# A change to a kernel

A Trainium2 kernel in raw Bass. Each change is traced through the code before it is run; then its result is given, and at the end why.

## The inputs

From the reference program:

~~~python
kernel_name = 'mk_metaformer_d1_conv_nchw128_r2_260359'
_drawn_inputs = setup_inputs
def setup_inputs(seed: int=0):
    np.random.seed(seed)
    _w = jnp.asarray
    def _rec_inputs():
        import jax
        import jax.numpy as jnp
        _gk = jax.random.key(seed)
        x = -0.0001636 + 1 * jax.random.normal(jax.random.fold_in(_gk, 1), (16, 64, 112, 112), jnp.float32)
        return x
    x = _rec_inputs()
    def _L0_conv_setup():
        import jax, jax.numpy as jnp
        import numpy as np
        key = jax.random.key(seed)
        k1, k2, k3 = jax.random.split(key, 3)
        B, C, H, W = (16, 64, 112, 112)
        x = jax.random.normal(k1, (B, C, H, W), dtype=jnp.float32)
        fan_in = 2 * 3 * 3
        bound = 1.0 / np.sqrt(fan_in)
        conv_w = jax.random.uniform(k2, (1, 2, 3, 3), jnp.float32, -bound, bound)
        conv_b = jax.random.uniform(k3, (1,), jnp.float32, -bound, bound)
        return {'x': x, 'conv_w': conv_w, 'conv_b': conv_b}
    _L0_conv_all = _L0_conv_setup()
    _L0_conv_in = {k: v for k, v in _L0_conv_all.items() if k in ('conv_w', 'conv_b')}
    del _L0_conv_all
    def _L0_ffn_setup():
        import jax, jax.numpy as jnp
        import numpy as np
        B, N, D, C, E, K = (8, 4096, 64, 64, 8, 2)
        key = jax.random.key(seed)
        k0, k1, k2 = jax.random.split(key, 3)
        x = jax.random.normal(k0, (B, N, D), dtype=jnp.float32)
        router_w = jax.random.normal(k1, (D, E), dtype=jnp.float32) * 0.05
        router_b = jnp.zeros((E,), dtype=jnp.float32)
        expert_w = jax.random.normal(k2, (E, D, C), dtype=jnp.float32) * (1.0 / np.sqrt(D))
        expert_b = jnp.zeros((E, C), dtype=jnp.float32)
        return {'x': x, 'router_w': router_w, 'router_b': router_b, 'expert_w': expert_w, 'expert_b': expert_b}
    _L0_ffn_all = _L0_ffn_setup()
    _L0_ffn_in = {k: v for k, v in _L0_ffn_all.items() if k in ('router_w', 'router_b', 'expert_w', 'expert_b')}
    del _L0_ffn_all
    return {'x': x, 'L0_conv_conv_w': _L0_conv_in['conv_w'], 'L0_conv_conv_b': _L0_conv_in['conv_b'], 'L0_ffn_router_w': _L0_ffn_in['router_w'], 'L0_ffn_router_b': _L0_ffn_in['router_b'], 'L0_ffn_expert_w': _L0_ffn_in['expert_w'], 'L0_ffn_expert_b': _L0_ffn_in['expert_b']}
def setup_inputs(seed=0):
    import zlib
    import numpy as np
    out = dict(_drawn_inputs(seed))
    spreads = {'L0_ffn_router_b': (0.0, 0.1), 'L0_ffn_expert_b': (0.0, 0.1)}
    factors = {}
    for name, (base, spread) in spreads.items():
        noise = np.random.default_rng([zlib.crc32(name.encode()), seed]).standard_normal(out[name].shape)
        drawn = base * np.exp(spread * noise) if base else spread * noise
        out[name] = jnp.asarray(drawn.astype(out[name].dtype))
    for name, factor in factors.items():
        out[name] = (out[name] * factor).astype(out[name].dtype)
    return out
~~~

## The kernel

This version passes the check below. Parts that the changes do not touch are left out, as marked.

~~~python
from contextlib import ExitStack
import numpy as np
import concourse.bass as bass
from concourse import mybir
F32 = mybir.dt.float32
BF16 = mybir.dt.bfloat16
F16 = mybir.dt.float16
ALU = mybir.AluOpType
ACT = mybir.ActivationFunctionType
AX = mybir.AxisListType
B, CH, H, W = 16, 64, 112, 112
E = 8
P = 128
PAIRS = B // 2
ROWS = 8
STEPS = H // ROWS
TOK = ROWS * W
HALF = TOK // 2
GRP = 4
NGRP = ROWS // GRP
KT = E // 2
UNITS = 2 * KT
LN = E + 2
T1N = CH + LN
CC = P + CH + 1
XA = 7
EARLY_LOADS = 4
EARLY = 6
JOIN = 6
QUADS = 4
LAG = 2
QN = 2 * E + 2
SB = 64
QUAD = 32
B_LO = 4
QG, QB_HI, QA, QM = B_LO, B_LO + E, 2 * E, 2 * E + 1
BLOCK, AGAIN = QUAD - QN, QG
D_PAIR = (0, 1, 3, 0, 1, 3)
P_PAIR = 2
ND, NP = 6, 2
D_PLACE = (1, 2, 4, 5, 6, 8)
P_PLACE = (3, 7)
EPS1, EPS2 = 1e-6, 1e-5
BIG = 1e30
ROOT = ("guess", "u_a", "t_a", "q_a", "y_a", "u_b", "w_b")
ROOT_GAIN = 8.0 / 3.0
SQRT_CH = 8.0
R_UNIT = SQRT_CH / ROOT_GAIN
HALF_ROUTER = ("top", "ge", "key", "key_max", "oh1", "dl", "top2", "d", "ge2", "key2", "key_max2", "oh2")
B_LATE = ("ge2_1", "key2_1", "key_max2_1", "oh2_1")
B_DVE = (tuple(n + "1" for n in ROOT) + ("r1", "av", "part_sum", "v2")
         + tuple(n + "2" for n in ROOT) + ("r2", "rho") + tuple(n + "_0" for n in HALF_ROUTER)
         + tuple(n + "_1" for n in HALF_ROUTER if n + "_1" not in B_LATE))
B_POOL = ("lg_0", "bias_0", "lg_1", "bias_1", "m1_0", "m2_0", "qb_0", "qg_0", "m1_1", "m2_1", "qb_1",
          "qg_1")
B_NORM = ("e1", "pool_max", "pool_mean", "am", "e2")
B_ACT = ("sig", "wide_0", "qa_0", "g1_0", "g2_0", "wide2_0", "wide_1", "g1_1", "g2_1", "qa_1", "wide2_1")
GUESS = 0x5F3759DF
def bias_col(e):
    return e if e < B_LO else E + e
def rows_of(b, copy, col):
    base = b * SB + copy * QUAD
    low = col - AGAIN * copy
    return [base + col] + ([base + QN + low] if 0 <= low < BLOCK else [])
def bias_rows(b):
    low = [0 if e < B_LO else 1 for e in range(0, E, B_LO)]
    plain = [rows_of(b, 0, bias_col(e))[0] for e in range(0, E, B_LO)]
    plain += [rows_of(b, c, bias_col(e))[1] for e, c in zip(range(0, E, B_LO), low)]
    return plain, [rows_of(b, 1, bias_col(e))[0] for e in range(0, E, B_LO)]
# ... lines 70 to 90 left out
    g = np.zeros((P, (KT + 2) * P), np.float32)
    for b in range(2):
        for copy in range(2):
            for e in range(E):
                lo = e // 2 * P + e % 2 * CH
                g[rows_of(b, copy, QG + e), lo:lo + CH] = 1.0
        g[rows_of(b, 1, QA), KT * P + b * CH:KT * P + (b + 1) * CH] = 1.0
    g[:, (KT + 1) * P:] = np.eye(P)
    return f, g
def gated_expert_program(nc, x, conv_w, conv_b, router_w, router_b, expert_w, expert_b, const_f, const_g, out):
    xv = x.rearrange("(q b) c h w -> q (b c) (h w)", b=2)
    ov = out.rearrange("(q b) c h w -> q (b c) (h w)", b=2)
    with ExitStack() as ctx:
        def sb(name, shape, dt=F32):
            return ctx.enter_context(nc.sbuf_tensor(name, shape, dt))
        def ps(name, shape, dt=F32):
            return ctx.enter_context(nc.psum_tensor(name, shape, dt))
        def sem(name):
            return ctx.enter_context(nc.semaphore(name))
        cf = sb("cf", [P, CC + 3 * W + E + P + 2])
        cg = sb("cg", [P, (KT + 2) * P], F16)
        gx = sb("gx", [P, UNITS, 2, HALF])
        gx_flat = gx[:, :, :, :].rearrange("p u b t -> p (u b t)")
        centre = cf[:, 0:P]
        centre_one = cf[:, P:P + CH]
        mean_col = cf[:, P + CH:CC]
        shift = [cf[0:W, CC + kw * W:CC + (kw + 1) * W] for kw in range(3)]
        prio_c = CC + 3 * W
        prio_in = cf[0:W, prio_c:prio_c + E]
        bias_c = prio_c + E
        bias_base = cf[:, bias_c:bias_c + P]
        high_sign = cf[:, bias_c + P:bias_c + P + 1]
        low_row = cf[:, bias_c + P + 1:bias_c + P + 2]
        cg_load = gx_flat[:, 0:(KT + 2) * P]
        wst = gx_flat[:, (KT + 2) * P:(KT + 2) * P + KT * CH]
        ident = cg[0:W, (KT + 1) * P:(KT + 1) * P + W]
        rhs1 = sb("rhs1", [P, T1N])
        wr = sb("wr", [P, E])
        wc = sb("wc", [P, KT * CH])
        bh = sb("bh", [P, P], F16)
        bw = sb("bw", [P, P], F16)
        cwb = sb("cwb", [W, 18])
        cb = sb("cb", [W, 1])
        prio = sb("prio", [W, E], BF16)
        brb = sb("brb", [W, E])
        band = sb("band", [W, 6, W])
        powers = sb("powers", [W, 3])
        ones = sb("ones", [P, 1])
        xa = sb("xa", [P, XA, TOK])
        xct = sb("xct", [W, 2, 2 * ROWS, CH])
        sq = sb("sq", [W, 2 * ROWS, CH])
        early_l = sb("early_l", [W, EARLY * ROWS, 2, LN])
        early_s = sb("early_s", [W, 2, EARLY * ROWS * 2])
        logit_mean = sb("logit_mean", [W, H, 2, LN])
        stats = sb("stats", [W, 2, 2 * H])
        pooled = sb("pooled", [W, 2, 2, H + 2])
        r1 = sb("r1", [W, 2 * H])
        sig = sb("sig", [W, 2 * H])
        avm = sb("avm", [W, 2, 2 * H])
        av, am = avm[:, 0, :], avm[:, 1, :]
        e = sb("e", [W, 2 * H])
        p = sb("p", [W, 2 * H])
        u = sb("u", [W, 2 * H])
        gap = sb("gap", [W, 2 * H])
        rhos = sb("rhos", [W, 2, 2 * H])
        top = sb("top", [W, 2 * H])
        top2 = sb("top2", [W, 2 * H])
        part_sum, r2, v2 = gap, gap, top2
        key_max = sb("key_max", [W, 2 * H], BF16)
        g1 = sb("g1", [W, 2 * H])
        g2 = sb("g2", [W, 2 * H])
        lg = sb("lg", [W, 2 * H, E])
        band_part = lg[:, :, :].rearrange("w n e -> w (n e)")[:, 0:W]
        dl = sb("dl", [W, 2 * H, E])
        key = sb("key", [W, 2 * H, E], BF16)
        oh1 = sb("oh1", [W, 2 * H, E], BF16)
        ge = sb("ge", [W, 2 * H, E], BF16)
        oh2 = sb("oh2", [W, 2 * H, E], BF16)
        q = sb("q", [W, H, 2 * QN])
        parts = sb("parts", [W, 2, ROWS, 2 * SB], F16)
        s = sb("s", [P, 2, TOK], F16)
        gs = sb("gs", [P, NP, 2, HALF])
        xd = sb("xd", [P, 2, 2, TOK])
        xc = sb("xc", [P, 2, TOK])
        a1s = sb("a1s", [P, 2, TOK])
        tt = sb("tt", [P, 2, TOK])
        ot = sb("ot", [P, 2, TOK])
        gb = ps("gb", [P, 4, 512])
        moe = ps("moe", [P, 2, 512])
        tm = ps("tm", [P, 2, 512])
        conv_out = tm[0:W, 0, 0:2 * H]
        turn_out = tm[:, 1, :].bitcast(F16)
        ld_first = sem("ld_first")
        ld_const = sem("ld_const")
        ld_bias = sem("ld_bias")
        setup_pe = sem("setup_pe")
        setup_dve = sem("setup_dve")
        setup_pool = sem("setup_pool")
        setup_ones = sem("setup_ones")
        ld_xa = [sem(f"ld_xa{i}") for i in range(XA)]
        ld_xd = [sem(f"ld_xd{i}") for i in range(2)]
        ld_xc = [sem(f"ld_xc{i}") for i in range(2)]
        stored = [sem(f"stored{i}") for i in range(2)]
        centred = sem("centred")
        centred_out = sem("centred_out")
        squared = sem("squared")
        maxed = sem("maxed")
        summed = sem("summed")
        joined = sem("joined")
        b_act = sem("b_act")
        b_dve = sem("b_dve")
        b_late = sem("b_late")
        b_pool = sem("b_pool")
        b_norm = sem("b_norm")
        pool_squared = sem("pool_squared")
        convolved = sem("convolved")
        part1 = sem("part1")
        rest1 = sem("rest1")
        turned = sem("turned")
        s_ready = sem("s_ready")
        spread_d = sem("spread_d")
        spread_p = sem("spread_p")
        gate_out = sem("gate_out")
        scaled_d = sem("scaled_d")
        scaled_p = sem("scaled_p")
        a1_spread = sem("a1_spread")
        a1_out = sem("a1_out")
        scaled_x = sem("scaled_x")
        mixed = sem("mixed")
        final = sem("final")
        FIRST_LOADS, LOADS, BIAS_LOADS = 3 * 16, 5 * 16, 12 * 16
        POOL_SETUP = 5 + 1 + 6 * 5 + 1 + 4
        def at(r, first, per, n):
            return (r - first) * per + n
        def due(count):
            return count > 0
        def a_at(r, per_step, step, n):
            if r >= PAIRS:
                return PAIRS * STEPS * per_step
            return at(r, 0, per_step * STEPS, per_step * step + n)
        def b_at(r, per_round, n):
            return at(r, 1, per_round, n)
        def c_at(r, per_step, v, n):
            return at(r, 2, per_step * STEPS, per_step * v + n)
        def slot_at(r, v, add):
            return at(r, 2, add * STEPS // 2, add * (v // 2 + 1))
        def on(r, v):
            return 0 <= (r - 2) * STEPS + v < PAIRS * STEPS
        JOINS = 2
        b_sem = {B_DVE: b_dve, B_LATE: b_late, B_NORM: b_norm, B_POOL: b_pool, B_ACT: b_act}
        def squared_at(r, step, n):
            if r == 0:
                return step * QUADS // NGRP + min(n, QUADS // NGRP)
            steps = min(r, PAIRS) * STEPS + (step if r < PAIRS else 0)
            return QUADS * steps - STEPS * QUADS // NGRP + (n if r < PAIRS else 0)
        def summed_at(r, step, g):
            if r == 0:
                return NGRP * step + g + 1
            return NGRP * STEPS + step + (step + 1) // 2 + 1 + (1 - step % 2 if g == 1 else 0)
        def b_done(eng, r, ops, name):
            if due(count := b_at(r, len(ops), ops.index(name) + 1)):
                eng.wait_ge(b_sem[ops], count)
        ROOT_END = {1: "t_a1", 2: "y_a1", 3: "r1", 6: "v2", 7: "t_a2", 8: "y_a2", 9: "rho"}
        HALF_END = {12: "top_0", 13: "ge_0", 14: "key_max_0", 15: "oh1_0", 16: "dl_0", 17: "d_0", 18: "ge2_0",
                    19: "key2_0", 20: "key_max2_0", 21: "oh2_0", 22: "top_1", 23: "ge_1", 24: "key_max_1",
                    25: "oh1_1", 26: "dl_1", 27: "d_1"}
        LATE_END = {0: "ge2_1", 4: "key_max2_1", 5: "oh2_1"}
        def vector_place(eng, r, place):
            if r <= PAIRS and place in ROOT_END:
                b_done(eng, r, B_DVE, ROOT_END[place])
            if place in HALF_END and (r == PAIRS or place == 15) and r <= PAIRS:
                b_done(eng, r, B_DVE, HALF_END[place])
            if PAIRS <= r <= PAIRS + 1 and place in LATE_END:
                b_done(eng, r - 1, B_LATE, LATE_END[place])
        def centre_pairs(r):
            early = [moe, gb[:, 0:2, :], gb[:, 2:4, :], tm]
            return [tm] if r >= 2 else early[0:4 - r]
        def centre_pair(r, step, g):
            pairs = centre_pairs(r)
            pair = pairs[(NGRP * step + g) % len(pairs)]
            return pair[0:W, :, 0:GRP * T1N].rearrange("w b (j n) -> w b j n", j=GRP)
        def read_out(eng, r, step, g):
            if due(count := a_at(r, NGRP, step, g)):
                eng.wait_ge(centred_out, count)
        def logits_at(step):
            return (early_l, step * ROWS) if step < EARLY else (logit_mean, step * ROWS)
        def stats_at(step):
            n = step % STEPS
            return (early_s if n < EARLY else stats), 2 * ROWS * n
        def quadrants(v):
            return parts[:, v % 2, :, :].rearrange("w j (i k) -> w (j i) k", k=QUAD) \
                .rearrange("w (t c) k -> w t c k", c=2)
        def high_again(v):
            high = parts[:, v % 2, :, :]
            return bass.AP(high.tensor, high.offset,
                           [high.ap[0], [2 * QUAD, 2 * ROWS], [QUAD + AGAIN, 2], [1, BLOCK]])
        def q_blocks(v, stride, n):
            rows = q[:, v * ROWS:(v + 1) * ROWS, :]
            return bass.AP(rows.tensor, rows.offset, [rows.ap[0], [QN, 2 * ROWS], [stride, 2], [1, n]])
        p_int, e_int = p[:, :].bitcast(mybir.dt.int32), e[:, :].bitcast(mybir.dt.int32)
        q_tokens = q[:, :, :].rearrange("w h (b k) -> w (h b) k", b=2)
        by_image = "w (h b) -> w b h"
        first, second = slice(0, H), slice(H, 2 * H)
        def wide(t, rows=slice(0, 2 * H)):
            return t[:, rows].unsqueeze(2).to_broadcast([W, rows.stop - rows.start, E])
        prios = prio[:, :].unsqueeze(1).to_broadcast([W, H, E])
        block = ctx.enter_context(nc.Block())
        @block.sync
        def _(sp):
            def load_a(pair, step):
                src = xv[bass.ds(pair, 1), :, step * TOK:(step + 1) * TOK].rearrange("a p t -> p (a t)")
                sp.dma_start(xa[:, step % XA, :], src).then_inc(ld_xa[step % XA], 16)
            def load_xd(r, pairs, v):
                if due(count := c_at(r, ND, v - 2, ND)):
                    sp.wait_ge(scaled_d, count)
                pair = pairs[2] if v >= 0 else pairs[3]
                cols = slice((v % STEPS) * TOK, (v % STEPS + 1) * TOK)
                for b in range(2):
                    src = xv[bass.ds(pair, 1), b * CH:(b + 1) * CH, cols].rearrange("a p t -> p (a t)")
                    for half in range(2):
                        sp.dma_start(xd[half * CH:(half + 1) * CH, v % 2, b, :], src).then_inc(ld_xd[v % 2], 16)
            def load_xc(r, pairs, v):
                if due(count := c_at(r, NP, v - 2, NP)):
                    sp.wait_ge(scaled_p, count)
                pair = pairs[2] if v >= 0 else pairs[3]
                src = xv[bass.ds(pair, 1), :, (v % STEPS) * TOK:(v % STEPS + 1) * TOK].rearrange("a p t -> p (a t)")
                sp.dma_start(xc[:, v % 2, :], src).then_inc(ld_xc[v % 2], 16)
            def store(r, pairs, v):
                if due(count := c_at(r, 2, v, 2)):
                    sp.wait_ge(final, count)
                pair = pairs[2] if v >= 0 else pairs[3]
                dst = ov[bass.ds(pair, 1), :, (v % STEPS) * TOK:(v % STEPS + 1) * TOK].rearrange("a p t -> p (a t)")
                sp.dma_start(dst, ot[:, v % 2, :]).then_inc(stored[v % 2], 16)
            def loads_a(r, pair, steps):
                for step in steps:
                    if due(count := a_at(r, NGRP, step - XA + 1, 0)):
                        sp.wait_ge(centred, count)
                    load_a(pair, step)
            def body(r, A, steps=STEPS):
                pairs = [r - n for n in range(4)]
                lead = XA - 1 if r < 2 else 2
                for step in range(steps):
                    v = step - LAG
                    if A:
                        begin = (EARLY_LOADS if r == 0 else 0) if step == 0 else step + lead
                        loads_a(r, pairs[0], range(begin, min(step + lead + 1, STEPS)))
                    if on(r, v + 1):
                        load_xc(r, pairs, v + 1)
                        load_xd(r, pairs, v + 1)
                    if on(r, v - 1):
                        store(r, pairs, v - 1)
            sp.dma_start(cf[:, :], const_f).then_inc(ld_first, 16)
            load_a(0, 0)
            sp.dma_start(wr[0:CH, :], router_w).then_inc(ld_first, 16)
            sp.dma_start(wr[CH:P, :], router_w).then_inc(ld_first, 16)
            for step in range(1, EARLY_LOADS):
                load_a(0, step)
            for dst, src in (
                (cg_load, const_g),
                (wst.rearrange("p (k c) -> p k c", k=KT), expert_w.rearrange("(k e) d c -> (e d) k c", e=2)),
                (cwb[:, :], conv_w.rearrange("o c h w -> o (c h w)").to_broadcast([W, 18])),
                (cb[:, :], conv_b.rearrange("(o n) -> o n", o=1).to_broadcast([W, 1])),
                (brb[:, :], router_b.rearrange("(o n) -> o n", o=1).to_broadcast([W, E])),
            ):
                sp.dma_start(dst, src).then_inc(ld_const, 16)
            sp.wait_ge(ld_first, FIRST_LOADS)
            for b in range(2):
                col = bias_c + b * CH
                for n, row in enumerate(sum(bias_rows(b), [])):
                    e = n % 2 * B_LO
                    sp.dma_start(cf[row:row + B_LO, col:col + CH], expert_b[e:e + B_LO, :]).then_inc(ld_bias, 16)
            body(0, True)
            body(1, True)
            body(2, True)
            for r in range(3, PAIRS):
                body(r, True)
            body(PAIRS, False)
            body(PAIRS + 1, False)
            body(PAIRS + 2, False, LAG + 1)
            for sl in range(2):
                sp.wait_ge(stored[sl], 16 * PAIRS * STEPS // 2)
        @block.tensor
        def _(pe):
            pe.wait_ge(ld_first, FIRST_LOADS)
            pe.matmul(gb[:, 1, 0:E], centre, wr[:, :], start=True, stop=True)
            pe.matmul(gb[:, 2, 0:1], centre, mean_col, start=True, stop=True).then_inc(setup_pe, 1)
            pe.wait_ge(setup_dve, 1)
            def centre_rows(r, step, g):
                if g == 0:
                    if due(count := at(r, 0, STEPS // XA * 16, (step // XA + 1) * 16)):
                        pe.wait_ge(ld_xa[step % XA], count)
                read_out(pe, r, step, g + 1 - len(centre_pairs(r)))
                v = step - LAG
                if on(r, v + 1) and g == 0:
                    if due(count := c_at(r, 1, v + 1, 1)):
                        pe.wait_ge(s_ready, count)
                if on(r, v + 1) and g == 1:
                    if due(count := c_at(r, 1, v + 1, 1)):
                        pe.wait_ge(a1_out, count)
                if step == 2 and g == 1 and r >= 2:
                    b_done(pe, r, B_ACT, "sig")
                pair = centre_pair(r, step, g)
                for j in range(GRP):
                    row = g * GRP + j
                    for b in range(2):
                        chans = slice(b * CH, (b + 1) * CH)
                        last = pe.matmul(pair[:, b, j, :],
                                         xa[chans, step % XA, row * W:(row + 1) * W], rhs1[chans, :],
                                         start=True, stop=True)
                last.then_inc(centred, 1)
            def turn(r, step, v):
                if due(count := c_at(r, 1, v, 1)):
                    pe.wait_ge(rest1, count)
                read_out(pe, r, step, 0)
                if due(count := c_at(r, 1, v - 1, 1)):
                    pe.wait_ge(a1_out, count)
                for j in range(ROWS):
                    for b in range(2):
                        last = pe.transpose(turn_out[b * SB:(b + 1) * SB, j * W:(j + 1) * W],
                                            parts[:, v % 2, j, b * SB:(b + 1) * SB], ident)
                last.then_inc(turned, 1)
            def spread(v, k, c, slot):
                for b in range(2):
                    rows = slice(b * SB + slot * QUAD, b * SB + (slot + 1) * QUAD)
                    last = pe.matmul(gb[:, 2 * slot + b, 0:HALF], cg[rows, k * P:(k + 1) * P],
                                     s[rows, v % 2, c * HALF:(c + 1) * HALF], start=True, stop=True)
                return last
            def spread_for_dve(r, v, i):
                if i == 0:
                    if due(count := c_at(r, NP, v, 1)):
                        pe.wait_ge(gate_out, count)
                elif i == 3:
                    if due(count := c_at(r, NP, v, 2)):
                        pe.wait_ge(gate_out, count)
                else:
                    before = {1: 0, 2: 2, 4: 3, 5: 5}[i]
                    if due(count := c_at(r, ND, v, before)):
                        pe.wait_ge(scaled_d, count)
                spread(v, D_PAIR[i], i // 3, 1 if i in (0, 3) else 0).then_inc(spread_d, 1)
            def spread_for_pool(r, v, j):
                if j == 0:
                    if due(count := c_at(r, 1, v, 1)):
                        pe.wait_ge(s_ready, count)
                    if due(count := c_at(r, ND, v - 1, 4)):
                        pe.wait_ge(scaled_d, count)
                else:
                    if due(count := c_at(r, ND, v, 1)):
                        pe.wait_ge(scaled_d, count)
                spread(v, P_PAIR, j, 1).then_inc(spread_p, 1)
            def spread_a1(r, step, v, A, Bp):
                if due(count := c_at(r, 1, v, 1)):
                    pe.wait_ge(s_ready, count)
                if A:
                    read_out(pe, r, step, 1)
                if Bp and step == 2:
                    b_done(pe, r, B_ACT, "sig")
                for c in range(2):
# ... lines 448 to 452 left out
            def biases(r, v, c):
                if due(count := c_at(r, 2, v - 1, c + 1)):
                    pe.wait_ge(final, count)
                for b in range(2):
                    pe.matmul(moe[b * CH:(b + 1) * CH, c, 0:HALF], bw[:, b * CH:(b + 1) * CH],
                              s[:, v % 2, c * HALF:(c + 1) * HALF],
                              start=True, stop=False, skip_group_check=True)
            def experts(u, k, c):
                for b in range(2):
                    last = pe.matmul(moe[b * CH:(b + 1) * CH, c, 0:HALF], wc[:, k * CH:(k + 1) * CH],
                                     gx[:, u, b, :], start=False, stop=(k == KT - 1), skip_group_check=True)
                last.then_inc(mixed, 1)
            def experts_of_dve(r, v, i):
                if due(count := c_at(r, ND, v, i + 1)):
                    pe.wait_ge(scaled_d, count)
                experts(i, D_PAIR[i], i // 3)
            def experts_of_pool(r, v, j):
                if due(count := c_at(r, NP, v, j + 1)):
                    pe.wait_ge(scaled_p, count)
                experts(ND + j, P_PAIR, j)
# ... lines 473 to 485 left out
            def expert_weights():
                pe.wait_ge(ld_const, LOADS)
                read_out(pe, 1, 0, 0)
                pe.matmul(tm[:, 1, 0:KT * CH], centre, wst, start=True, stop=True).then_inc(setup_pe, 1)
            def early_body(r, Bp):
                for step in range(STEPS):
                    for g in range(NGRP):
                        centre_rows(r, step, g)
                    if Bp and step == 2:
                        pe.wait_ge(setup_pool, POOL_SETUP)
                        convolve(r, False)
                        expert_weights()
            def body(r, A, Bp, steps=STEPS):
                for step in range(steps):
                    v = step - LAG
                    cur, ahead = on(r, v), on(r, v + 1)
                    if not (A or Bp) and on(r, v - 1):
                        experts_of_dve(r, v - 1, 5)
                    if cur:
                        spread_for_dve(r, v, 1)
                        spread_for_pool(r, v, 1)
                    if (A or Bp) and on(r, v - 1):
                        experts_of_dve(r, v - 1, 5)
                    if ahead:
# ... lines 510 to 521 left out
                    if cur:
                        if not (A or Bp):
                            experts_of_dve(r, v, 2)
                        spread_for_dve(r, v, 4)
                    if ahead:
                        spread_for_pool(r, v + 1, 0)
                    if Bp and step == 2:
                        convolve(r, A)
                    if (A or Bp) and cur:
                        experts_of_dve(r, v, 2)
                    if ahead:
# ... lines 533 to 555 left out
        def _(dve):
# ... lines 557 to 563 left out
            def channel_max(r, step, g):
                if due(count := a_at(r, NGRP, step, g + 1)):
                    dve.wait_ge(centred_out, count)
                to, lo = stats_at(step)
                if step == 0 and g == 0:
                    if due(count := at(r, 0, JOINS, 0)):
                        dve.wait_ge(joined, count)
                cols = slice(2 * GRP * g, 2 * GRP * (g + 1))
                dve.tensor_reduce(to[:, 0, lo + cols.start:lo + cols.stop], xct[:, step % 2, cols, :], AX.X, ALU.max) \
                   .then_inc(maxed, 1)
            def channel_sum(r, step, g):
                if r == 0 and g == 1:
                    dve.wait_ge(pool_squared, step + 1)
                else:
                    dve.wait_ge(squared, squared_at(r, step, 2 * (g + 1)))
                to, lo = stats_at(step)
                cols = slice(2 * GRP * g, 2 * GRP * (g + 1))
                dve.tensor_reduce(to[:, 1, lo + cols.start:lo + cols.stop], sq[:, cols, :], AX.X, ALU.add) \
                   .then_inc(summed, 1)
# ... lines 583 to 605 left out
            def own(r, name):
                b_done(dve, r, B_DVE, name)
            def largest(to, of, rows):
                return dve.tensor_reduce(to[:, rows], of[:, rows, :], AX.X, ALU.max)
            def at_top(of, t, rows):
                return dve.tensor_tensor(ge[:, rows, :], of[:, rows, :], wide(t, rows), ALU.is_ge)
            def tie_key(r, h, rows):
                own(r, f"ge_{h}")
                dve.tensor_tensor(key[:, rows, :], ge[:, rows, :], prios, ALU.mult).then_inc(b_dve, 1)
            def first_of_ties(r, h, rows):
                own(r, f"key_{h}")
                largest(key_max, key, rows).then_inc(b_dve, 1)
            def second_tie_key(r, h, rows, group):
                b_done(dve, r, group, f"ge2_{h}")
                dve.tensor_tensor(key[:, rows, :], ge[:, rows, :], prios, ALU.mult).then_inc(b_sem[group], 1)
            def second_of_ties(r, h, rows, group):
                b_done(dve, r, group, f"key2_{h}")
                largest(key_max, key, rows).then_inc(b_sem[group], 1)
            def first_expert(r, h, rows):
                b_done(dve, r, B_ACT, f"wide_{h}")
                dve.tensor_tensor(oh1[:, rows, :], prios, ge[:, rows, :], ALU.is_equal).then_inc(b_dve, 1)
            def logits_left(r, h, rows):
                own(r, f"oh1_{h}")
                dve.scalar_tensor_tensor(out=dl[:, rows, :], in0=oh1[:, rows, :], scalar=-BIG, in1=lg[:, rows, :],
                                         op0=ALU.mult, op1=ALU.add).then_inc(b_dve, 1)
            def second_logit(r, h, rows):
                own(r, f"dl_{h}")
                largest(top2, dl, rows).then_inc(b_dve, 1)
                own(r, f"top2_{h}")
                dve.tensor_tensor(gap[:, rows], top2[:, rows], top[:, rows], ALU.subtract).then_inc(b_dve, 1)
            def second_at_top(r, h, rows, group):
                own(r, f"top2_{h}")
                at_top(dl, top2, rows).then_inc(b_sem[group], 1)
            def second_expert(r, h, rows, group):
                b_done(dve, r, B_ACT, f"wide2_{h}")
                dve.tensor_tensor(oh2[:, rows, :], prios, ge[:, rows, :], ALU.is_equal).then_inc(b_sem[group], 1)
# ... lines 642 to 666 left out
            def late_router(r, place):
                if place == 0:
                    second_at_top(r, 1, second, B_LATE)
                elif place == 4:
                    second_tie_key(r, 1, second, B_LATE)
                    second_of_ties(r, 1, second, B_LATE)
                elif place == 5:
                    second_expert(r, 1, second, B_LATE)
            def root_guess(r, n):
                b_done(dve, r, B_NORM, f"e{n}")
                dve.tensor_scalar(p_int, e_int, -0.5, float(GUESS), ALU.mult, ALU.add).then_inc(b_dve, 1)
            def square_times_e(r, n, before, tag, scalar):
                own(r, before)
                dve.tensor_tensor(u[:, :], p[:, :], p[:, :], ALU.mult).then_inc(b_dve, 1)
                own(r, f"u_{tag}{n}")
                dve.scalar_tensor_tensor(out=u[:, :], in0=u[:, :], scalar=scalar, in1=e[:, :],
                                         op0=ALU.mult, op1=ALU.mult).then_inc(b_dve, 1)
            def third_order(r, n):
                own(r, f"t_a{n}")
                dve.scalar_tensor_tensor(out=u[:, :], in0=u[:, :], scalar=-10.0 / 3.0, in1=u[:, :],
                                         op0=ALU.add, op1=ALU.mult).then_inc(b_dve, 1)
                own(r, f"q_a{n}")
                dve.scalar_tensor_tensor(out=p[:, :], in0=u[:, :], scalar=5.0, in1=p[:, :],
                                         op0=ALU.add, op1=ALU.mult).then_inc(b_dve, 1)
            def second_order(r, n, to):
                square_times_e(r, n, f"y_a{n}", "b", -0.5 / ROOT_GAIN ** 2)
                own(r, f"w_b{n}")
                dve.scalar_tensor_tensor(out=to[:, :], in0=u[:, :], scalar=1.5, in1=p[:, :],
                                         op0=ALU.add, op1=ALU.mult).then_inc(b_dve, 1)
# ... lines 696 to 707 left out
            def scale(r):
                own(r, "r2")
                if due(count := b_at(r - 1, len(B_POOL), 0)):
                    dve.wait_ge(b_pool, count)
                dve.scalar_tensor_tensor(out=rhos[:, r % 2, :], in0=av, scalar=1.0, in1=r2[:, :],
                                         op0=ALU.add, op1=ALU.mult).then_inc(b_dve, 1)
# ... lines 714 to 736 left out
            def early_body(r, Bp):
                for step in range(STEPS):
                    channel_max(r, step, 0)
                    if step > 0 and (not Bp or step % 2 == 1):
                        channel_sum(r, step - 1, 1)
                    if step == 0 and Bp:
                        channel_sum(r - 1, STEPS - 1, 1)
                    if Bp:
                        gate(r, step, False)
                    if Bp and step == 4:
                        dve.wait_ge(setup_pe, 2)
                        dve.tensor_scalar(wc[:, :], tm[:, 1, 0:KT * CH], R_UNIT, None, ALU.mult).then_inc(setup_dve, 1)
# ... lines 749 to 791 left out
        def _(act):
# ... lines 793 to 795 left out
            def centred_to_sbuf(r, step, g):
                if g == 0:
                    if due(count := a_at(r, NGRP, step - 1, 0)):
                        act.wait_ge(maxed, count)
                    if due(count := squared_at(r, step - 1, 0)):
                        act.wait_ge(squared, count)
                    if r == 0 and step > 1 or r == 1 and step < 2:
                        act.wait_ge(pool_squared, r * STEPS + step - 1)
                    if step == 0:
                        if due(count := at(r, 0, JOINS, 0)):
                            act.wait_ge(joined, count)
                    if step in (EARLY, STEPS // 2) and r > 0:
                        b_done(act, r, B_POOL, "lg_0" if step == EARLY else "lg_1")
                if due(count := a_at(r, NGRP, step, g + 1)):
# ... lines 810 to 817 left out
            def square(r, step, quad):
                if quad % 2 == 0:
                    if due(count := a_at(r, NGRP, step, quad // 2 + 1)):
                        act.wait_ge(centred_out, count)
                    if due(count := squared_at(r, step, quad - 2)):
                        act.wait_ge(squared, count)
                    if r == 1 or r == 2 and step == 0:
                        act.wait_ge(summed, summed_at(r, step - 1, quad // 2) if step > 0 else
                                    summed_at(r - 1, STEPS - 1, quad // 2))
# ... lines 827 to 831 left out
            def square_group(r, step, g):
                act.wait_ge(centred_out, a_at(r, NGRP, step, g + 1))
                if r > 0 or step > 0:
                    act.wait_ge(summed, summed_at(r, step - 1, g) if step > 0 else summed_at(r - 1, STEPS - 1, g))
                if step > 0:
                    act.wait_ge(squared, squared_at(r, step - 1, 2 * (g + 1)))
                cols = slice(2 * GRP * g, 2 * GRP * (g + 1))
                act.activation(sq[:, cols, :], xct[:, step % 2, cols, :], ACT.Square).then_inc(squared, 2)
            def part_one(r, v):
                if due(count := c_at(r, 1, v - 2, 1)):
                    act.wait_ge(turned, count)
                if v in (0, STEPS // 2):
                    h = 2 * v // STEPS
                    if due(count := b_at(r, len(B_POOL), B_POOL.index(f"qg_{h}") + 1 - len(B_POOL))):
                        act.wait_ge(b_pool, count)
                    if due(count := b_at(r, len(B_ACT), B_ACT.index(f"qa_{h}") + 1 - len(B_ACT))):
                        act.wait_ge(b_act, count)
                act.activation(quadrants(v)[:, :, :, 0:QN], q_blocks(v, 0, QN), ACT.Copy).then_inc(part1, 1)
            def turned_to_sbuf(r, v):
                if due(count := c_at(r, 1, v, 1)):
                    act.wait_ge(turned, count)
                if due(count := c_at(r, UNITS, v - 2, 7)):
                    act.wait_ge(mixed, count)
                act.activation(s[:, v % 2, :], turn_out[:, 0:TOK], ACT.Copy).then_inc(s_ready, 1)
            def gate_to_sbuf(r, v, j):
                if due(count := c_at(r, NP, v, j + 1)):
                    act.wait_ge(spread_p, count)
                if due(count := c_at(r, NP, v - 1, j + 1)):
                    act.wait_ge(scaled_p, count)
                act.activation(gs[:, j, :, :], gb[:, 2:4, 0:HALF], ACT.Copy).then_inc(gate_out, 1)
            def a1_to_sbuf(r, v):
                if due(count := c_at(r, 1, v, 1)):
                    act.wait_ge(a1_spread, count)
                if due(count := c_at(r, 1, v - 2, 1)):
                    act.wait_ge(scaled_x, count)
                act.activation(a1s[:, v % 2, :].rearrange("p (c t) -> p c t", c=2), tm[:, :, 0:HALF], ACT.Identity,
                               bias=ones[:, :], scale=1.0).then_inc(a1_out, 1)
# ... lines 869 to 880 left out
            def gate_of_conv(r):
                if due(count := b_at(r, 1, 1)):
                    act.wait_ge(convolved, count)
                act.activation(sig[:, :].rearrange(by_image, b=2), conv_out.rearrange("w (b h) -> w b h", b=2),
                               ACT.Sigmoid, bias=cb[:, :], scale=1.0).then_inc(b_act, 1)
            def affine_to_q(r, h):
                rows = (first, second)[h]
                if due(count := c_at(r, 1, (h + 1) * STEPS // 2, 0)):
                    act.wait_ge(rest1, count)
                b_done(act, r, B_NORM, "am")
                act.activation(q_tokens[:, rows, QA:QA + 2], avm[:, :, rows].rearrange("w k n -> w n k"), ACT.Copy) \
                   .then_inc(b_act, 1)
            def widen(r, h, again):
                rows = (first, second)[h]
                b_done(act, r, B_LATE if again and h == 1 else B_DVE, f"key_max{again}_{h}")
                act.activation(ge[:, rows, :], wide(key_max, rows), ACT.Copy).then_inc(b_act, 1)
            def gates(r, h):
                rows = (first, second)[h]
                b_done(act, r, B_DVE, f"d_{h}")
                act.activation(g1[:, rows], gap[:, rows], ACT.Sigmoid, scale=-1.0).then_inc(b_act, 1)
                act.activation(g2[:, rows], gap[:, rows], ACT.Sigmoid, scale=1.0).then_inc(b_act, 1)
            def router(r, step):
                if step == 7:
                    widen(r, 0, "")
                elif step == 9:
                    gates(r, 0)
                elif step == 10:
                    widen(r, 0, "2")
                elif step == 12:
                    widen(r, 1, "")
            def late_router(r, step):
                if step == 0:
                    gates(r, 1)
                elif step == 2:
                    widen(r, 1, "2")
            def first_body():
                for step in range(STEPS):
                    centred_to_sbuf(0, step, 0)
                    square_group(0, step, 0)
                    centred_to_sbuf(0, step, 1)
                    if step == JOIN:
                        join_early(0)
# ... lines 923 to 939 left out
            def body(r, A, Bp, steps=STEPS, tail=True):
                for step in range(steps):
# ... lines 942 to 951 left out
                    if Bp:
                        router(r, step)
                    if A and step > 0:
                        square(r, step - 1, 3)
                    if step == 0 and 2 < r <= PAIRS:
                        square(r - 1, STEPS - 1, 3)
                    if A:
                        centred_to_sbuf(r, step, 0)
                        square(r, step, 0)
                    if ahead:
                        gate_to_sbuf(r, v + 1, 0)
                    if Bp and step == 2:
                        gate_of_conv(r)
                    if ahead:
                        a1_to_sbuf(r, v + 1)
                    if A:
                        square(r, step, 1)
                    if Bp and step == 8:
                        affine_to_q(r, 0)
                    if tail and step == 0:
                        affine_to_q(r - 1, 1)
                    if A and step == JOIN:
                        join_early(r)
                    if A:
# ... lines 976 to 979 left out
            second_body(1)
            body(2, True, True)
            for r in range(3, PAIRS):
                body(r, True, True)
            body(PAIRS, False, True)
            body(PAIRS + 1, False, False)
            body(PAIRS + 2, False, False, LAG + 1, False)
        @block.gpsimd
        def _(pool):
            done = [0]
            def link(ins):
                done[0] += 1
                ins.then_inc(setup_pool, 1)
                pool.wait_ge(setup_pool, done[0])
            link(pool.memset(pooled[:, :, :, :], 0.0))
            link(pool.memset(parts[:, :, :, :], 0.0))
            link(pool.memset(powers[:, 0:1], CH * EPS1))
            link(pool.memset(powers[:, 1:2], CH * EPS2))
            link(pool.memset(powers[:, 2:3], -0.5))
            def square_group(step):
                pool.wait_ge(centred_out, a_at(0, NGRP, step, 2))
                if step > 0:
                    pool.wait_ge(summed, summed_at(0, step - 1, 1))
                cols = slice(2 * GRP, 4 * GRP)
                pool.tensor_tensor(sq[:, cols, :], xct[:, step % 2, cols, :], xct[:, step % 2, cols, :], ALU.mult) \
                    .then_inc(pool_squared, 1)
            def setup_of_band(n):
                for kw in range(3):
                    weight = cwb[:, 3 * n + kw:3 * n + kw + 1].to_broadcast([W, W])
                    link(pool.tensor_tensor(band[:, n, :] if kw == 0 else band_part, shift[kw], weight, ALU.mult))
                    if kw > 0:
                        link(pool.tensor_tensor(band[:, n, :], band[:, n, :], band_part, ALU.add))
            def setup_of_biases():
                link(pool.tensor_copy(bh[:, :], bias_base))
                link(pool.tensor_tensor(bias_base, bias_base, low_row.to_broadcast([P, P]), ALU.mult))
                link(pool.tensor_tensor(bh[:, :], bh[:, :], high_sign.to_broadcast([P, P]), ALU.mult))
                link(pool.tensor_tensor(bw[:, :], bias_base, bh[:, :], ALU.add))
            pool.wait_ge(ld_first, FIRST_LOADS)
            for step in range(STEPS):
                square_group(step)
                if step == 1:
                    pool.wait_ge(ld_const, LOADS)
                    link(pool.tensor_copy(prio[:, :], prio_in))
                elif 2 <= step < 8:
                    setup_of_band(step - 2)
                elif step == 8:
                    link(pool.tensor_copy(cg[:, :], cg_load))
                elif step == 9:
                    pool.wait_ge(ld_bias, BIAS_LOADS)
                    setup_of_biases()
            def scale_unit(r, v, j):
                if j == 0:
                    if due(count := slot_at(r, v, 64)):
                        pool.wait_ge(ld_xd[v % 2], count)
                if due(count := c_at(r, NP, v, j + 1)):
                    pool.wait_ge(gate_out, count)
                if due(count := c_at(r, UNITS, v - 1, P_PLACE[j])):
                    pool.wait_ge(mixed, count)
                pool.tensor_tensor(gx[:, ND + j, :, :], gs[:, j, :, :],
                                   xd[:, v % 2, :, j * HALF:(j + 1) * HALF], ALU.mult).then_inc(scaled_p, 1)
            def rest_one(r, v):
                if due(count := c_at(r, 1, v, 1)):
                    pool.wait_ge(part1, count)
                pool.tensor_tensor(quadrants(v)[:, :, :, QN:QUAD], q_blocks(v, AGAIN, BLOCK), high_again(v),
                                   ALU.subtract).then_inc(rest1, 1)
            def scale_x(r, v):
                sl = v % 2
                if due(count := slot_at(r, v, 16)):
                    pool.wait_ge(ld_xc[sl], count)
                if due(count := c_at(r, 1, v, 1)):
                    pool.wait_ge(a1_out, count)
                if due(count := c_at(r, 2, v - 2, 2)):
                    pool.wait_ge(final, count)
                pool.tensor_tensor(tt[:, sl, :], xc[:, sl, :], a1s[:, sl, :], ALU.mult).then_inc(scaled_x, 1)
            def own(r, name):
                b_done(pool, r, B_POOL, name)
            def bias_cols(rows):
                cols = q_tokens[:, rows, 0:QA]
                return bass.AP(cols.tensor, cols.offset, [cols.ap[0], [QN, H], [QB_HI, 2], [1, B_LO]])
            def halves(t, rows):
                return t[:, rows, :].rearrange("w n (i e) -> w n i e", i=2)
            def logits_scaled(r, h):
                rows = (first, second)[h]
                if h == 0:
                    b_done(pool, r, B_DVE, "rho")
                    if due(count := b_at(r, len(B_POOL), 0)):
                        pool.wait_ge(b_pool, count)
                    if due(count := at(r, 0, JOINS, 0)):
                        pool.wait_ge(joined, count)
                pool.tensor_tensor(lg[:, rows, :].rearrange("w (h b) e -> w h b e", b=2),
                                   logit_mean[:, h * H // 2:(h + 1) * H // 2, :, 0:E],
                                   rhos[:, r % 2, rows].rearrange("w (h b) -> w h b", b=2).unsqueeze(3)
                                   .to_broadcast([W, H // 2, 2, E]), ALU.mult).then_inc(b_pool, 1)
            def logits_biased(r, h):
                rows = (first, second)[h]
                own(r, f"lg_{h}")
                pool.tensor_tensor(lg[:, rows, :], lg[:, rows, :],
                                   brb[:, :].unsqueeze(1).to_broadcast([W, H, E]), ALU.add).then_inc(b_pool, 1)
            def first_gates(r, h):
                rows = (first, second)[h]
                b_done(pool, r, B_DVE, f"dl_{h}")
                b_done(pool, r, B_ACT, f"g1_{h}")
                pool.tensor_tensor(lg[:, rows, :], oh1[:, rows, :], wide(g1, rows), ALU.mult).then_inc(b_pool, 1)
            def second_gates(r, h):
                rows = (first, second)[h]
                b_done(pool, r, (B_DVE, B_LATE)[h], f"oh2_{h}")
                b_done(pool, r, B_ACT, f"g2_{h}")
                pool.tensor_tensor(dl[:, rows, :], oh2[:, rows, :], wide(g2, rows), ALU.mult).then_inc(b_pool, 1)
            def summed_gates(r, h):
                rows = (first, second)[h]
                own(r, f"m2_{h}")
                if due(count := c_at(r, 1, (h + 1) * STEPS // 2, 0)):
                    pool.wait_ge(part1, count)
                    pool.wait_ge(rest1, count)
                pool.tensor_tensor(bias_cols(rows), halves(lg, rows), halves(dl, rows), ALU.add).then_inc(b_pool, 1)
            def scaled_gates(r, h):
                rows = (first, second)[h]
                own(r, f"qb_{h}")
                rho = rhos[:, r % 2, rows].unsqueeze(2).unsqueeze(3).to_broadcast([W, H, 2, B_LO])
                pool.tensor_tensor(q_tokens[:, rows, QG:QG + E].rearrange("w n (i e) -> w n i e", i=2),
                                   bias_cols(rows), rho, ALU.mult).then_inc(b_pool, 1)
            def root_of(r, n, of):
                if n == 1:
                    pool.wait_ge(squared, squared_at(r, 0, 0))
                    if r <= 2:
                        pool.wait_ge(summed, summed_at(r - 1, STEPS - 1, 1))
                    if due(count := at(r, 0, JOINS, 0)):
                        pool.wait_ge(joined, count)
                    if due(count := b_at(r, len(B_DVE), 0)):
                        pool.wait_ge(b_dve, count)
                else:
                    b_done(pool, r, B_DVE, "v2")
                pool.tensor_tensor(e[:, :], of, powers[:, n - 1:n].to_broadcast([W, 2 * H]), ALU.add) \
                    .then_inc(b_norm, 1)
            def to_pool(r):
                b_done(pool, r, B_DVE, "r1")
                if due(count := a_at(r, NGRP, 0, 0)):
                    pool.wait_ge(maxed, count)
                if due(count := at(r, 0, JOINS, 0)):
                    pool.wait_ge(joined, count)
                if due(count := b_at(r, 1, 0)):
                    pool.wait_ge(convolved, count)
                pool.tensor_tensor(pooled[:, 0, :, 1:H + 1], stats[:, 0, :].rearrange(by_image, b=2),
                                   r1[:, :].rearrange(by_image, b=2), ALU.mult).then_inc(b_norm, 1)
                pool.tensor_tensor(pooled[:, 1, :, 1:H + 1], logit_mean[:, :, :, E + 1].rearrange("w h b -> w b h"),
                                   r1[:, :].rearrange(by_image, b=2), ALU.mult).then_inc(b_norm, 1)
            def affine_of_mean(r):
                b_done(pool, r, B_DVE, "av")
                pool.tensor_tensor(am.rearrange("w (h b) -> w h b", b=2), av.rearrange("w (h b) -> w h b", b=2),
                                   logit_mean[:, :, :, E], ALU.mult).then_inc(b_norm, 1)
            def router(r, step):
                if step == 0:
                    root_of(r, 1, stats[:, 1, :])
                elif step == 3:
                    affine_of_mean(r)
                    root_of(r, 2, v2[:, :])
                elif step == 5:
                    logits_scaled(r, 0)
                    logits_biased(r, 0)
                elif step == 6:
                    logits_scaled(r, 1)
                elif step == 9:
                    first_gates(r, 0)
                elif step == 11:
                    second_gates(r, 0)
                elif step == 12:
                    summed_gates(r, 0)
                elif step == 13:
                    scaled_gates(r, 0)
            def router_late(r, step):
                if step == 7:
                    logits_biased(r, 1)
            def router_tail(r, step):
                if step == 0:
                    first_gates(r, 1)
                elif step == 2:
                    second_gates(r, 1)
                elif step == 4:
                    summed_gates(r, 1)
                    scaled_gates(r, 1)
            def early_body(r):
                for step in range(STEPS):
                    router(r, step)
                    router_late(r, step)
                    if step == 1:
                        to_pool(r)
            def body(r, Bp, steps=STEPS, tail=True):
                for step in range(steps):
                    v = step - LAG
                    cur, ahead, parting = on(r, v), on(r, v + 1), on(r, v + 2)
                    if cur:
                        vector_place(pool, r, 2 * step)
                        scale_unit(r, v, 1)
                    if parting:
                        rest_one(r, v + 2)
                    if Bp:
                        router(r, step)
                    if ahead:
                        vector_place(pool, r, 2 * step + 1)
                    if tail:
                        router_tail(r - 1, step)
                    if Bp:
                        router_late(r, step)
                    if ahead:
                        scale_unit(r, v + 1, 0)
                        scale_x(r, v + 1)
                    if Bp and step == 1:
                        to_pool(r)
            early_body(1)
            body(2, True)
            for r in range(3, PAIRS):
                body(r, True)
            body(PAIRS, True)
            body(PAIRS + 1, False)
            body(PAIRS + 2, False, LAG + 1, False)
_INS = ['x', 'L0_conv_conv_w', 'L0_conv_conv_b', 'L0_ffn_router_w', 'L0_ffn_router_b', 'L0_ffn_expert_w',
        'L0_ffn_expert_b']
_OUT = ((B, CH, H, W), 'float32')
def kernel(**inputs):
    import concourse.bacc as _bacc
    from concourse.bass_utils import run_bass_kernel_spmd as _run
    nc = _bacc.Bacc("TRN2", target_bir_lowering=False, num_devices=1)
    arrays, args = {}, []
    named = [(name, np.ascontiguousarray(inputs[name])) for name in _INS]
    named += list(zip(("const_f", "const_g"), constant_arrays()))
    for name, a in named:
        arrays[f"in_{name}_dram"] = a
        args.append(nc.dram_tensor(f"in_{name}_dram", a.shape, mybir.dt.from_np(a.dtype), kind="ExternalInput").ap())
    args.append(nc.dram_tensor("out_0_dram", _OUT[0], mybir.dt.from_np(np.dtype(_OUT[1])), kind="ExternalOutput").ap())
    gated_expert_program(nc, *args)
    r = _run(nc, [arrays], core_ids=[0])
    return r.results[0]["out_0_dram"]
~~~

## The check

Each version is built for the chip and then run in the instruction-level simulator with its race detector on. The run must end, and the outputs must be finite and agree with the reference within bounds. A version can fail by a data race, a semaphore race, a deadlock, NaN or inf, wrong values, a read of memory that it has not written, or a refusal by the build. The simulator fills memory that was never written with NaN and refuses most reads of bytes that still belong to an earlier tile.

## Change 1, to the kernel above

~~~diff
--- before.py
+++ after.py
@@ -258,7 +258,7 @@
         def vector_place(eng, r, place):
             if r <= PAIRS and place in ROOT_END:
                 b_done(eng, r, B_DVE, ROOT_END[place])
-            if place in HALF_END and (r == PAIRS or place == 15) and r <= PAIRS:
+            if place in HALF_END and (r == PAIRS or place in (15, 19)) and r <= PAIRS:
                 b_done(eng, r, B_DVE, HALF_END[place])
             if PAIRS <= r <= PAIRS + 1 and place in LATE_END:
                 b_done(eng, r - 1, B_LATE, LATE_END[place])
@@ -1147,7 +1147,7 @@
                 elif step == 13:
                     scaled_gates(r, 0)
             def router_late(r, step):
-                if step == 7:
+                if step == 9:
                     logits_biased(r, 1)
             def router_tail(r, step):
                 if step == 0:
~~~

### Trace

1. Hunk by hunk.
- `vector_place`: the tuple `(15, 19)` makes place 19 wait on `HALF_END[19]` = `key2_0` (semaphore `b_dve`) in every round up to PAIRS, not only when r == PAIRS.
- `router_late`: `logits_biased(r, 1)` moves from Pool step 7 to step 9. It touches `lg[:, second]`, `brb` and `b_pool`.

2. Can the place 19 wait stop Pool for ever? Pool's `body` calls `vector_place(pool, r, 2 * step + 1)`, so place 19 falls in step 9 when `ahead`. In step 9, v = 7, and `scale_unit(r, 7, 1)` is issued before it; `scale_unit(r, 8, 0)` comes after. The Vector queue reaches `key2_0` after `ge2_0` and `top2_0`. Those lean on `dl_0`, `oh1_0` and ACT's `wide_0`. On Pool they need only `bias_0`, from step 5. The ACT gate copy for v = 8, j = 0 needs `scaled_p` of v = 7, j = 0, issued in Pool step 8. The printed lines show no cycle. `half_router`, `gate` and the order inside the Vector body are left out, so a Vector unit ahead of `key2_0` cannot be fully checked. The round r = PAIRS already takes this wait, although that round has other neighbours.

3. What order do Pool's `b_pool` increments now take? `B_POOL` is unchanged: lg_0 = 1, bias_0 = 2, lg_1 = 3, bias_1 = 4, m1_0 = 5, m2_0 = 6, m1_1... up to 12 per round. Before the change, step 5 gave 1 and 2, step 6 gave 3, step 7 gave bias_1 = 4, and step 9 gave `first_gates(r, 0)` = 5.

Now in step 9 of `early_body(1)` the lines are `router(r, step)` and then `router_late(r, step)`. In `body`, too, `router` precedes `router_late`. So `first_gates(r, 0)` (m1_0) raises `b_pool` to 4 and `logits_biased(r, 1)` raises it to 5. The two names have changed places, but the tuple has not.

4. Do Pool's own waits survive? `logits_biased(r, 1)` waits for `lg_1` = 3, which is correct. `summed_gates(r, 0)` waits for `m2_0` = 6, which is still the sixth. m1_0 writes `lg[:, first]` and bias_1 writes `lg[:, second]`, so these two are disjoint. ACT in `centred_to_sbuf` waits for `lg_0` and `lg_1` (1 and 3), both unmoved. Within Pool this closes.

5. Who reads the biased second half? The Vector chain for h = 1: `top_1`, `ge_1` and `logits_left`, which has `in1=lg[:, rows, :]`. The line that takes `top` is inside `half_router`, left out. Pool's completion of the biased logits is signalled by `b_pool` alone, and a wait by name through `b_done(dve, r, B_POOL, "bias_1")` means `b_at(r, 12, 4)`. For r = 1 that is 4; for r = 2 it is 16. After the change that value arrives with m1_0, while bias_1 may not have started.

6. Could another chain order bias_1 before `top_1`? For r = 2, Pool's `scale_unit(r, 8, 0)` follows bias_1 in step 9. ACT `gate_to_sbuf(r, 9, 0)` waits on its `scaled_p`, PE `spread_for_dve(r, 9, 0)` waits on `gate_out`, and Vector's unit for v = 9 comes around places 20 to 21. `top_1` sits at place 22 by `HALF_END`. So in later rounds this chain may well hide the mistake.

7. Does that chain exist in round 1? `on(1, v)` is `0 <= -14 + v`, which is false for v up to 13. Pool's `early_body(1)` issues no `scale_unit` and calls no `vector_place`. After step 9 it issues only m2_0, qb_0 and qg_0, in steps 11 to 13. The Vector path to `top_1` goes through `oh2_0`, then ACT's `wide2_0`, `key_max2_0` and `key2_0`, none of which waits on Pool beyond bias_0. ACT's Pool waits in round 1 are `pool_squared` for step < 2 and `b_pool` at 1 and 3. Nothing printed covers bias_1.

8. Result in round 1: with `b_pool` at 4, Pool is free to be adding `brb` into `lg[:, second]` while Vector reduces and later subtracts from the same bytes. The Trainium skill's overview says engines run independently and synchronise only through semaphores, and that unsynced access to the same memory is a hazard. The new place 19 wait makes Pool wait for Vector, the opposite direction, and is absent from `early_body`.

9. Weighing: the surest fault is the exchange of counts 4 and 5 on `b_pool`, first met in round 1 as a Pool write against a Vector read of `lg[:, second]`. The counts come from one engine in a fixed order, so the wait itself is deterministic and this is not a semaphore race. Wrong values would need an actual late finish, whereas the missing order exists on every schedule. A hang from place 19 is less likely. The uncertainty is the hidden wait line in `half_router`. The forecast is a data race.

Verdict before the run: it fails with a data race (chance of passing: 8 in 100).

### Result

The version failed with a data race.

~~~text
RaceCondition: Single-core race (core 0)
READ(lg) without proper synchronization with prior op WRITE(lg) which is Pool instruction #70, but this READ is only synchronized with Pool instructions through #69.
Prior Instruction I-21479 :  PL TensorTensor wait:S[b_pool]>=3 out=[dt.float32@lg_set+896:[[1792, 112], [1, 896]]] in=[dt.float32@lg_set+896:[[1792, 112], [1, 896]], dt.float32@brb_set:[[8, 112], [0, 112], [1, 8]]] op=AluOpType.add  update:S[b_pool]++1
Current Instruction I-12881 : DVE TensorReduce wait:S[b_pool]>=4 out=[dt.float32@top_set+112:[[224, 112], [1, 112]]] in=[dt.float32@lg_set+896:[[1792, 112], [8, 112], [1, 8]]] op=AluOpType.max axis=AxisListType.X  update:S[b_dve]++1
~~~

## Trying a fix

Step 3 found the exchange of places, steps 5 and 7 the uncovered read. DVE's `top_1` reduction waits `b_pool>=4`, covering Pool through #69; `bias_1` is #70. Recording the new order in `B_POOL` keeps both moves and corrects every wait by name, unlike restoring a step.

~~~diff
--- before.py
+++ after.py
@@ -52,5 +52,5 @@
          + tuple(n + "2" for n in ROOT) + ("r2", "rho") + tuple(n + "_0" for n in HALF_ROUTER)
          + tuple(n + "_1" for n in HALF_ROUTER if n + "_1" not in B_LATE))
-B_POOL = ("lg_0", "bias_0", "lg_1", "bias_1", "m1_0", "m2_0", "qb_0", "qg_0", "m1_1", "m2_1", "qb_1",
+B_POOL = ("lg_0", "bias_0", "lg_1", "m1_0", "bias_1", "m2_0", "qb_0", "qg_0", "m1_1", "m2_1", "qb_1",
           "qg_1")
 B_NORM = ("e1", "pool_max", "pool_mean", "am", "e2")
~~~

The tuple now matches Pool's issue order in `early_body` and `body`, so `bias_1` becomes count 5 and the Vector wait covers the add. The length stays 12 and the other counts hold. The new risk is a deadlock: `top_1` now truly needs an add behind `g1_0` and, from round 2, behind `key2_0`. Both should precede place 22, though left-out Vector and ACT lines leave some doubt. Chance of passing: 88 in 100.

The patched version passed the check.

The run confirms that the exchange of places was the fault and that no deadlock followed in the simulator; the patched version was not run on a chip. The patch cures the race: `top_1` now waits for the count that `bias_1` raises. Both moves stay, and nothing of the change is given up. Another place to mend is `router_late`, called before `router` in step 9. No run tested the place 19 wait alone.

## Why change 1 failed

The deciding rule comes from the code: `b_done` turns a name into a count by its place in the tuple, so a wait by name is sure to cover the named instruction only if the engine issues that instruction's increment no later than its place in the tuple. Before the change, `if step == 7:` in `router_late` put the add of `brb` ahead of `first_gates(r, 0)`, and that order alone made the Vector wait cover the write.

A chip would be exposed too: the Trainium skill's overview says engines synchronise only through semaphores and calls unsynchronised access to one memory a hazard. Whether a chip run would read unbiased logits was not tested.

The trace in hindsight. Steps 3, 5 and 7 decided it. The message confirms the wait that step 5 could only infer for the left-out `half_router`.

Two slips. In step 3, "m2_0 = 6, m1_1..." skips two names. `qb_0` is 7, `qg_0` is 8 and `m1_1` is 9; the total of 12 is right. In step 7, the list of ACT's Pool waits in round 1 likely omits one, since the body of that round is left out: `affine_to_q` (`qa_0`, which `B_ACT` places before `wide2_0`) waits for `am` on `b_norm`, which Pool raises. Pool issues `am` in step 3, before `bias_1`, so that wait does not order the write and the conclusion stands.

Step 2 on a hang rested partly on left-out lines. The failing run stopped at the race and left it open; the patched version keeps the place 19 wait and ran to its end, so that wait does not hang in the simulator. Step 6 on later rounds is settled by neither run.

To carry over. When an operation is moved between steps and its semaphore counts come from a tuple of names, recount the issue order on that engine against the tuple. Check first the round that lacks the other pipeline waits.
